# A change to a kernel

A Trainium2 kernel in raw Bass. Each change is traced through the code before it is run; then its result is given, and at the end why.

## The inputs

From the reference program:

~~~python
kernel_name = 'mk_vit_tower_postln_d2_tok_img1024_r4_194d34'
~~~

The reference program's inputs, by name, type and shape:

~~~text
x: float32 [8, 256, 64, 2]
L0_tok_log_dt: float32 [256]
L0_tok_inv_A_real: float32 [256, 64]
L0_tok_A_imag: float32 [256, 64]
L0_tok_B_ri: float32 [256, 64, 2]
L0_attn_Wqkv: float32 [256, 768]
L0_attn_Wout: float32 [256, 256]
L0_attn_head_scales: float32 [8]
L0_attn_head_dirs: float32 [8, 3]
L0_ffn_ln_g: float32 [256]
L0_ffn_ln_b: float32 [256]
L0_ffn_wq: float32 [256, 256]
L0_ffn_wk: float32 [256, 256]
L0_ffn_wv: float32 [256, 256]
L0_ffn_wo: float32 [256, 256]
L0_ffn_gate_w: float32 [8, 256]
L0_ffn_w1: float32 [8, 256, 1024]
L0_ffn_b1: float32 [8, 1024]
L0_ffn_w2: float32 [8, 1024, 256]
L0_ffn_b2: float32 [8, 256]
L1_attn_Wq: float32 [256, 128]
L1_attn_Wk: float32 [256, 128]
L1_attn_Wv: float32 [256, 256]
L1_attn_Wgk1: float32 [256, 16]
L1_attn_Wgk2: float32 [16, 128]
L1_attn_bgk2: float32 [128]
L1_attn_Wg: float32 [256, 256]
L1_attn_Wo: float32 [256, 256]
L1_attn_gw: float32 [64]
L1_ffn_W1: float32 [8, 256, 1024]
L1_ffn_b1: float32 [8, 1024]
L1_ffn_W2: float32 [8, 1024, 256]
L1_ffn_b2: float32 [8, 256]
L1_ffn_Wg: float32 [256, 8]
L1_ffn_bg: float32 [8]
~~~

## The kernel

This version passes the check below. Parts that the changes do not touch are left out, as marked.

~~~python
import numpy as np
from contextlib import ExitStack
import concourse.bass as bass
from concourse import mybir
fp32 = mybir.dt.float32
f32r = mybir.dt.float32r
bf16 = mybir.dt.bfloat16
i32 = mybir.dt.int32
u32 = mybir.dt.uint32
ALU = mybir.AluOpType
ACT = mybir.ActivationFunctionType
AX = mybir.AxisListType
P = 128
B, T, D = 8, 256, 256
# ... lines 15 to 18 left out
class Counted:
    def __init__(self, eng, sem):
        self.eng, self.sem, self.n = eng, sem, 0
    def mark(self, ins):
        self.n += 1
        ins.then_inc(self.sem, 1)
        return ins
    def step(self, ins):
        self.mark(ins)
        self.eng.wait_ge(self.sem, self.n)
    def sync(self):
        if self.n:
            self.eng.wait_ge(self.sem, self.n)
class Weights:
    def __init__(self, nc, ctx, whole, io):
        def sb(name, shape):
            return ctx.enter_context(nc.sbuf_tensor(name, shape, fp32))
        def rows_view(ap):
            return ap.rearrange("(c p) n -> p c n", p=P)
        self.loaded = whole.enter_context(nc.semaphore("weights_loaded"))
# ... lines 39 to 50 left out
        def w_in(dst, src):
            self.loads.append((dst, src))
# ... lines 53 to 57 left out
        for dst, n in ((self.wq1, "wq"), (self.wk1, "wk"), (self.wv1, "wv"), (self.wo1, "wo")):
            w_in(dst[:, :, :], rows_view(io[f"L0_ffn_{n}"]))
# ... lines 60 to 71 left out
def s4_tokens(nc, ctx, whole, x, log_dt, inv_a_real, a_imag, b_ri, h0, ident, xs, weights):
    CH, HF, NB, NA = B, T // P, 64, 4
    HP, NG = P, 4
    GT = HP // NG
    M = CH * NA
    J = P // M
    TI = GT // J
    def sb(name, shape, dt=fp32):
        return ctx.enter_context(nc.sbuf_tensor(name, shape, dt))
    xin = sb("s4_x", [P, HF, CH, N_STATE, 2])
    bin_ = sb("s4_b", [P, HF, N_STATE, 2])
    ea = sb("s4_ea", [P, 2 + HF * N_STATE])
    ex = [sb(f"s4_ex{i}", [P, 2 + HF * N_STATE]) for i in range(3)]
    exi = sb("s4_exi", [P, 2 + HF * N_STATE], i32)
    aim = sb("s4_aim", [P, HF, N_STATE])
    q = [sb(f"s4_q{i}", [P, HF, N_STATE]) for i in range(5)]
    da = sb("s4_da", [P, 2, HF, N_STATE])
    cb = sb("s4_cb", [P, 2, CH, HF, N_STATE])
    ct = [sb(f"s4_ct{i}", [P, HF, CH, N_STATE]) for i in range(2)]
    dat = sb("s4_dat", [P, 2, HP])
    cbt = sb("s4_cbt", [P, 2, CH, HP])
    pw = [sb(f"s4_pw{i}", [P, 2, GT, NB]) for i in range(2)]
    cs = [sb(f"s4_cs{i}", [P, 2, GT, CH, NA]) for i in range(2)]
# ... lines 95 to 104 stand in the diff
    loaded, x_loaded, zeroed, doubled = (sem(f"s4_{n}") for n in ("loaded", "x_loaded", "zeroed", "doubled"))
# ... lines 106 to 111 stand in the diff
    NT = 2 + 2 * CH
    xr, xi = xin[:, :, :, :, 0], xin[:, :, :, :, 1]
    shape = [P, HF, CH, N_STATE]
    br, bi = (bin_[:, :, :, i].unsqueeze(2).to_broadcast(shape) for i in range(2))
    def cb_part(i):
        return cb[:, i].rearrange("p c f n -> p f c n")
    def cmul(v, s, temps, dst, src, d, n):
        shp = [P, GT] + n
        dr, di = d[:, 0, :], d[:, 1, :]
        for _ in n:
            dr, di = dr.unsqueeze(len(dr.shape)), di.unsqueeze(len(di.shape))
        dr, di = dr.to_broadcast(shp), di.to_broadcast(shp)
        size = 1
        for k in n:
            size *= k
        u, w = ([t[:, i, :, 0:size] for i in range(2)] for t in temps)
        if len(n) > 1:
            u = [z.rearrange("p t (a c) -> p t a c", a=n[0]) for z in u]
            w = [z.rearrange("p t (a c) -> p t a c", a=n[0]) for z in w]
        s.mark(v.tensor_tensor(u[0], src[0], dr, ALU.mult))
        s.mark(v.tensor_tensor(w[0], src[1], di, ALU.mult))
        s.mark(v.tensor_tensor(u[1], src[0], di, ALU.mult))
# ... lines 134 to 139 stand in the diff
            sp.dma_start(ea[:, 0:HF], log_dt).then_inc(loaded, 16)
            sp.dma_start(ea[:, HF:].rearrange("p (f n) -> p f n", f=HF),
                         inv_a_real.rearrange("(f p) n -> p f n", p=P)).then_inc(loaded, 16)
            sp.dma_start(aim[:, :, :], a_imag.rearrange("(f p) n -> p f n", p=P)).then_inc(loaded, 16)
            sp.dma_start(bin_[:, :, :, :], b_ri.rearrange("(f p) n r -> p f n r", p=P)).then_inc(loaded, 16)
            for f in range(HF):
                sp.dma_start(xin[:, f].rearrange("p c n r -> p c (n r)"),
                             x[:, f * P:(f + 1) * P].rearrange("c p n r -> p c (n r)")).then_inc(x_loaded, 16)
            for dst, src in weights.loads:
                sp.dma_start(dst, src).then_inc(weights.loaded, 16)
            for n in range(HF * NG):
                g, f = n // HF, n % HF
                sp.wait_ge(copied, n + 1)
                for j in range(J):
                    t0 = f * P + g * GT + j * TI
                    sp.dma_start(h0[t0:t0 + TI].rearrange("t c (a b) -> (c a) t b", b=NB),
                                 out[n % 4][j * M:(j + 1) * M, :, :]).then_inc(stored[n % 4], 16)
            for k in range(4):
                sp.wait_ge(stored[k], 16 * J * NG * HF // 4)
        @block.gpsimd
        def _(pool):
            nc.gpsimd.memset(ident[:, :], 0.0).then_inc(constants, 1)
            pool.wait_ge(constants, 1)
            nc.gpsimd.affine_select(out=ident[:, :], in_=ident[:, :], compare_op=ALU.not_equal, fill=1.0,
                                    base=0, pattern=[[-1, P]], channel_multiplier=1).then_inc(constants, 1)
            g_ = nc.gpsimd
            s = Counted(pool, psteps)
            pool.wait_ge(loaded, 16 * NLOAD)
            g_.tensor_scalar(bin_[:, :, :, :], bin_[:, :, :, :], 2.0, None, ALU.mult).then_inc(doubled, 1)
            pool.wait_ge(doubled, 1)
            pool.wait_ge(x_loaded, 16 * HF)
            s.mark(g_.tensor_tensor(cb_part(0), xr, br, ALU.mult))
            s.step(g_.tensor_tensor(ct[0][:, :, :, :], xi, bi, ALU.mult))
            g_.tensor_tensor(cb_part(0), cb_part(0), ct[0][:, :, :, :], ALU.subtract).then_inc(prepared, 1)
            nc.gpsimd.memset(zero[:, :], 0.0).then_inc(constants, 1)
            pool.wait_ge(constants, 3)
# ... lines 176 to 190 stand in the diff
                     [cg[:, i, :, :, 0:2] for i in range(2)], dk[7][:, :, tok], [CH, 2])
                pool.sem_inc(strides, 1)
            pool.wait_ge(zeroed, 16)
        @block.vector
        def _(dve):
            s = Counted(dve, steps)
            v = nc.vector
            dve.wait_ge(loaded, 16 * NLOAD)
            y, r, kf = ex
# ... lines 200 to 210 left out
            for f in range(HF):
                s.mark(v.tensor_scalar(a[:, f, :], ea[:, HF + f * N_STATE:HF + (f + 1) * N_STATE],
                                       ea[:, f:f + 1], -0.5, ALU.mult, ALU.mult))
                s.mark(v.tensor_scalar(b[:, f, :], aim[:, f, :], ea[:, f:f + 1], 0.5, ALU.mult, ALU.mult))
            s.sync()
            s.mark(v.tensor_tensor(m[:, :, :], b[:, :, :], b[:, :, :], ALU.mult))
            s.step(v.tensor_scalar(dn[:, :, :], a[:, :, :], -1.0, 1.0, ALU.mult, ALU.add))
            s.mark(v.tensor_tensor(dn[:, :, :], dn[:, :, :], dn[:, :, :], ALU.mult))
            s.step(v.tensor_tensor(w[:, :, :], a[:, :, :], a[:, :, :], ALU.mult))
            s.mark(v.tensor_tensor(dn[:, :, :], dn[:, :, :], m[:, :, :], ALU.add))
            s.step(v.tensor_tensor(w[:, :, :], w[:, :, :], m[:, :, :], ALU.add))
            s.mark(v.reciprocal(dn[:, :, :], dn[:, :, :]))
            s.step(v.tensor_scalar(w[:, :, :], w[:, :, :], -1.0, 1.0, ALU.mult, ALU.add))
            s.mark(v.tensor_tensor(da[:, 0, :, :], w[:, :, :], dn[:, :, :], ALU.mult))
            s.mark(v.scalar_tensor_tensor(da[:, 1, :, :], b[:, :, :], 2.0, dn[:, :, :], ALU.mult, ALU.mult))
            dve.wait_ge(doubled, 1)
            dve.wait_ge(x_loaded, 16 * HF)
            s.mark(v.tensor_tensor(cb_part(1), xr, bi, ALU.mult))
            s.step(v.tensor_tensor(ct[1][:, :, :, :], xi, br, ALU.mult))
# ... lines 230 to 253 stand in the diff
            for k in range(5):
                act.wait_ge(transposed, k + 1)
                for i in range(4 if k < 4 else 2):
                    n = 4 * k + i
# ... lines 258 to 278 stand in the diff
            pe.wait_ge(prepared, 2)
            pe.wait_ge(constants, 2)
            for n in range(NT):
                src = cb[:, n // CH, n % CH] if n < 2 * CH else da[:, n - 2 * CH]
                last = nc.tensor.transpose(ps[n // 4][:, (n % 4) * P:(n % 4 + 1) * P],
                                           src.rearrange("p f n -> p (f n)"), ident[:, :])
                if n % 4 == 3 or n == NT - 1:
                    last.then_inc(transposed, 1)
            pe.wait_ge(columns, 5)
# ... lines 288 to 293 stand in the diff
                            t = j * TI + i
                            for f in range(HF):
# ... lines 296 to 302 stand in the diff
class Signals:
    def __init__(self, nc, ctx, prefix):
        self.nc, self.ctx, self.prefix, self.all = nc, ctx, prefix, {}
    def __call__(self, name):
        if name not in self.all:
            self.all[name] = self.ctx.enter_context(self.nc.semaphore(f"{self.prefix}_{name}"))
        return self.all[name]
    def runs(self):
        numbers = sorted(x.num for x in self.all.values())
        starts = [n for n in numbers if n - 1 not in numbers]
# ... lines 313 to 322 left out
NTB = 4
# ... lines 324 to 328 left out
ST_LAG = 5
AV_LAG = ST_LAG + 1
MT_LAG = 1
PT_RING = 6
class Unit:
    def __init__(self, kind, pair, local, index, first):
# ... lines 335 to 345 left out
        self.group = index // 8
        self.third = (2 * pair + self.bb) % 3
        self.ends_group = local % 8 == 7
        self.ends_quad = local % self.quad == self.quad - 1
        self.first = first
class Plan:
# ... lines 352 to 383 left out
    def __init__(self):
        self.units, self.slots = [], []
        self.base, self.start = {}, {}
        work = {"x": [], "a": [], "b": []}
        for item in self.X_ORDER:
# ... lines 389 to 393 left out
            self.base[kind, pair], self.start[kind, pair] = len(self.units), len(self.slots)
            for local in range(0, 16 if kind == "X0" else 64, 2):
                two = [Unit(kind, pair, local + i, len(self.units) + i, self.base[kind, pair]) for i in range(2)]
# ... lines 397 to 400 left out
        for unit in self.units:
            unit.step = quads
            quads += unit.ends_quad
# ... lines 404 to 413 left out
    def needs(self, work):
# ... lines 415 to 418 left out
        for p in range(PAIRS):
# ... lines 420 to 422 left out
            after("X0", p, 7 + AV_LAG + 2, "Y2", p, 0)
            after("X1", p, 31 + AV_LAG + 2, "Y1a", p, 0)
            after("Y2", p - 1, 0, "X0", p, 1 + AV_LAG + 2)
            after("Y1a", p - 1, 0, "X1", p, 1 + AV_LAG + 2)
            if p >= 2:
                after("X0", p - 1 - (p == 2), 7 + ST_LAG, "Y3", p, 1)
                after("X0", p - 1 - (p == 2), 7 + AV_LAG, "Y3", p, 5)
            after("Y1b", p - 3, 24, "Y2", p, 6)
            after("X1", p - 1, 15 + AV_LAG, "Y2", p, 11)
            after("X1", p - 1, 31 + ST_LAG, "Y2s", p, 0)
        after("X0", 1, 7 + AV_LAG, "Y1a", 0, 0)
# ... lines 434 to 492 left out
    def last(self, slot, lag):
        two = self.two(slot, lag)
        return two[1] if two else None
# ... lines 496 to 527 left out
def main_loop(nc, ctx, whole, io, h0, x3, ident, weights):
    plan = Plan()
    uses = BankUses(plan.tickets)
    def sb(name, shape, dt=fp32, c=ctx):
        return c.enter_context(nc.sbuf_tensor(name, shape, dt))
# ... lines 533 to 537 left out
    onesr = sb("onesr", [P, T])
# ... lines 539 to 551 left out
    q1, k1 = sb("q1", [P, 2, 8, T], f32r), sb("k1", [P, 2, 8, T], f32r)
    v1 = sb("v1", [P, 3, 2, D])
    vpad = sb("vpad", [P, 2, 2, 8, 32])
    pt = [sb(f"pt{i}", [P, 2, 2 * T]) for i in range(PT_RING // 2)]
    acc = [sb(f"acc{i}", [P, T]) for i in range(2)]
    mx = sb("mx", [P, 2, 3, 8])
    mx_hl = sb("mx_hl", [P, 2, 2, P], f32r)
    mrow = sb("mrow", [P, 2, T], f32r)
# ... lines 560 to 568 left out
    dr = sb("dr", [P, 2])
    nat = {k: sb("nat_" + k, [P, 2, TOK], f32r) for k in ("q_hi", "q_lo", "k_hi", "k_lo")}
    shared = ExitStack()
    hid = sb("hid", [P, E_IT, FT0, T], fp32, shared)
# ... lines 573 to 579 left out
    scores_ps = ctx.enter_context(nc.psum_tensor("scores_ps", [P, 2, 512], fp32))
    turned_ps = ctx.enter_context(nc.psum_tensor("turned_ps", [P, 2, 512], fp32))
    ps = [scores_ps[:, 0, :], scores_ps[:, 1, :], turned_ps[:, 0, :], turned_ps[:, 1, :]] + \
        [ctx.enter_context(nc.psum_tensor(f"ps{i}", [P, 512], fp32)) for i in range(4, 8)]
    sg = Signals(nc, ctx, "m")
# ... lines 585 to 591 left out
    def half_free(p, bb):
        return plan.base["X1", p - 1] + 32 * (bb + 1) if p else 0
# ... lines 594 to 605 left out
    block = block_ctx.enter_context(nc.Block())
    @block.sync
    def _(sp):
# ... lines 609 to 613 left out
        def load_w(p, i):
# ... lines 615 to 617 left out
            dst, sem, _ = w_slot(p, i)
            name = ("L0_ffn_w1", "L0_ffn_w2")[i % 2]
            sp.dma_start(dst.rearrange("p (c n) -> p c n", n=(F0, D)[i % 2]),
                         rows_view(io[name][E_IT * p + i // 2])).then_inc(sem, 16)
# ... lines 622 to 628 left out
        def x_stream():
            for s in range(len(plan.slots)):
                if s == plan.start["X0", 1] + 7 + AV_LAG:
                    sp.wait_ge(sg("av_done"), plan.base["X0", 1] + 16)
# ... lines 633 to 678 left out
    def _(pool):
# ... lines 680 to 691 left out
        g.affine_select(out=mask_s[:, :], in_=mask_s[:, :], compare_op=ALU.is_ge, fill=NEG,
                        base=0, pattern=[[-1, P]], channel_multiplier=1).then_inc(constants, 1)
        g.affine_select(out=mask_t[:, :], in_=mask_t[:, :], compare_op=ALU.is_ge, fill=NEG,
                        base=0, pattern=[[1, P]], channel_multiplier=-1).then_inc(constants, 1)
        g.affine_select(out=mask_g[:, :], in_=mask_g[:, :], compare_op=ALU.is_ge, fill=0.0,
                        base=0, pattern=[[1, P]], channel_multiplier=-1).then_inc(constants, 1)
# ... lines 698 to 719 left out
    def _(pe):
        mm, tr = nc.tensor.matmul, nc.tensor.transpose
        def x_slot(s):
# ... lines 723 to 733 left out
            if vs:
                if vs[0].index:
                    pe.wait_ge(sg("st_exp"), vs[0].index // 2)
                pe.wait_ge(sg("mrow"), vs[0].group + 1)
# ... lines 738 to 748 left out
            for v in vs:
                if v.causal:
                    mask_blocks(ps[2 + v.index % 2], mask_t, "st_full")
        def scores(u, qb):
            r, bank = slice(u.row, u.row + 32), ps[u.index % 2]
            if u.causal:
                c, qk = u.bb * T, qk0[u.pair]
# ... lines 756 to 759 left out
            last = mm(bank[:, qb * T:(qb + 1) * T], q1[r, u.bb, u.tile, qb * P:(qb + 1) * P],
# ... lines 761 to 763 left out
        def scores_t(v, kt):
            r, bank = slice(v.row, v.row + 32), ps[2 + v.index % 2]
            if v.causal:
                c, qk = v.bb * T, qk0[v.pair]
                mm(bank[:, 0:T] if kt == 0 else bank[:, T:3 * P], qk[r, 1, v.tile, c + kt * P:c + (kt + 1) * P],
                   qk[r, 0, v.tile, c + kt * P:c + T], start=kt == 0, stop=False, skip_group_check=True)
            else:
                mm(bank[:, kt * T:(kt + 1) * T], k1[r, v.bb, v.tile, kt * P:(kt + 1) * P], q1[r, v.bb, v.tile, :],
                   start=kt == 0, stop=False, skip_group_check=True)
        def add_maxima(v):
            r = slice(v.row, v.row + 32)
            bank, rows, which = ps[2 + v.index % 2], mrow[r, v.group % 2, :], pick[r, v.lane, :]
            if v.causal:
                mm(bank[:, 0:T], which, rows, start=False, stop=False, skip_group_check=True)
                mm(bank[:, T:3 * P], which, mrow[r, v.group % 2, P:T], start=False, stop=False, skip_group_check=True)
            else:
                mm(bank[:, :].rearrange("p (k n) -> p k n", k=2), which, rows.unsqueeze(1).to_broadcast([32, 2, T]),
                   start=False, stop=True, skip_group_check=True).then_inc(sg("st_full"), 1)
        def mask_blocks(bank, mask, signal):
            mm(bank[:, :].rearrange("p (b k) -> p b k", b=2)[:, :, 0:P], identb[:, :],
               mask[:, :].unsqueeze(1).to_broadcast([P, 2, P]), start=False, stop=True,
               skip_group_check=True).then_inc(sg(signal), 1)
        norms_asked, rows_asked = [0], [0]
        def maxima_t(group):
            pe.wait_ge(sg("mx_split"), 2 * group + 2)
            if norms_asked[0]:
                pe.wait_ge(sg("norm"), norms_asked[0])
            if rows_asked[0]:
                pe.wait_ge(sg("mrow"), rows_asked[0])
            for qb in range(2):
                last = tr(ps[5][:, T + qb * P:T + (qb + 1) * P], mx_hl[:, group % 2, qb, :].bitcast(fp32), ident[:, :])
            last.then_inc(sg("mt_full"), 1)
            rows_asked[0] = group + 1
        def values(u):
            k = u.step
            if k:
                pe.wait_ge(sg("acc"), k)
            pe.wait_ge(sg("st_exp"), u.index // 2 + 1)
            if not u.causal:
                pe.wait_ge(sg("padded"), pads[u.group])
            elif u.local == 1:
                acted(pe, "v1", u.pair)
            for kt in range(2):
                for i in range(u.quad):
                    w = plan.units[u.index - u.quad + 1 + i]
                    rows = ps[4][i * w.vw:(i + 1) * w.vw]
                    data = pt[w.index // 2 % (PT_RING // 2)][:, w.index % 2, :]
                    if w.causal:
                        last = mm(rows[:, kt * P:T], v0[w.pair][:, 2 * w.bb + kt, w.head, :],
                                  data[:, 0:T] if kt == 0 else data[:, T:3 * P], start=kt == 0, stop=kt == 1)
                    else:
                        last = mm(rows[:, 0:T], vpad[:, (pads[w.group] - 1) % 2, kt, w.n, :],
                                  data[:, kt * T:(kt + 1) * T], start=kt == 0, stop=kt == 1)
            last.then_inc(sg("av_done"), u.quad)
        def outputs_t(u):
# ... lines 819 to 821 left out
            if rows_asked[0]:
                pe.wait_ge(sg("mrow"), rows_asked[0])
            for qb in range(2):
                last = tr(ps[5][:, qb * P:(qb + 1) * P], acc[u.step % 2][:, qb * P:(qb + 1) * P], ident[:, :])
            last.then_inc(sg("o_full"), 1)
            norms_asked[0] = u.step + 1
        pads, n = {}, 0
        for unit in plan.units:
            if not unit.causal and unit.n == 0:
                n += 1
                pads[unit.group] = n
# ... lines 833 to 847 stand in the diff
            if n >= 2:
                side, act, dve = uses.freed[n - 2]
                if act:
                    pe.wait_ge(sg("y_act_" + side), act)
                if dve:
                    pe.wait_ge(sg("y_dve_" + side), dve)
            return ps[6 + n % 2]
        def evicted(name, p):
            side, act, dve = uses.done(name, p)
            if act:
# ... lines 858 to 860 left out
        def transposes(src, name, p):
            for c in range(DC):
                bank = take(f"{name}{c}", p)
                for tb in range(NTB):
                    last = tr(bank[:, tb * P:(tb + 1) * P], src[:, tb, c * P:(c + 1) * P], ident[:, :])
# ... lines 866 to 871 left out
        def tokens(name, p, w, n, side):
# ... lines 873 to 878 left out
        def project(p, name, src, w, side):
            transposes(src, name + "_t", p)
# ... lines 881 to 883 left out
            for n in range(2):
                tokens(f"{name}_{n}", p, w, n, side)
                yield
        def y3(p):
# ... lines 888 to 895 left out
            for n in range(2):
                tokens(f"v{n}", p, wt.wqkv0[:, :, 2 * D:], n, "a")
                yield
        def y2(p):
# ... lines 900 to 911 left out
            for n in range(2):
                tokens(f"w{n}", p, wt.wv1, n, "a")
# ... lines 914 to 916 left out
        def spreading(p, bb):
            for j2 in (0, 2):
                for which in "qk":
                    banks = [take(f"{which}s{bb}{j2 + i}", p) for i in range(2)]
                    for t in range(2):
                        for part in ("_hi", "_lo"):
                            for i in range(2):
                                r = slice(32 * (j2 + i), 32 * (j2 + i) + 32)
                                last = mm(banks[i][:, t * T:(t + 1) * T], spread[which + part][r, :],
                                          nat[which + part][r, t, bb * T:(bb + 1) * T], start=part == "_hi",
# ... lines 927 to 932 left out
        def y1a(p):
# ... lines 934 to 940 left out
            for e in range(E_IT):
                mv_ = [tt["b"][:, c, :].rearrange("p (b k t) -> p k b t", b=2, k=2)[:, e] for c in range(DC)]
                w1, sem, count = w_slot(p, 2 * e)
                w1 = w1.rearrange("p (c n) -> p c n", c=DC)
                pe.wait_ge(sem, count)
                for n in range(4):
                    bank = take(f"up{e}{n}", p)
                    for f in (2 * n, 2 * n + 1):
                        for c in range(DC):
                            last = mm(bank[:, (f % 2) * T:(f % 2 + 1) * T], w1[:, c, f * P:(f + 1) * P], mv_[c],
# ... lines 951 to 953 left out
                w2, sem, count = w_slot(p, 2 * e + 1)
                w2 = w2.rearrange("p (c n) -> p c n", c=FT0)
                pe.wait_ge(sem, count)
# ... lines 957 to 1038 left out
            for stage, p in plan.ORDER["b"]:
                yield from {"Y1a": y1a, "Y1b": y1b}[stage](p)
        pe.wait_ge(ready, 1)
        pe.wait_ge(constants, N_CONST)
        pe.wait_ge(sg("ones_col"), 6)
        pe.wait_ge(sg("b1_in"), 16)
        tr(ps[0][:, 0:8 * FT0], b1r[:, :], ident[0:8 * FT0, 0:8 * FT0]).then_inc(sg("b1_full"), 1)
        plan.weave(x_stream(), a_stream(), b_stream())
    @block.scalar
    def _(act):
# ... lines 1049 to 1066 stand in the diff
                    act.wait_ge(sg("st_full"), v.index + 1)
                    if v.index >= PT_RING:
                        old = plan.units[v.index - PT_RING]
                        act.wait_ge(sg("av_done"), old.index - old.local % old.quad + old.quad)
                    wide = 3 * P if v.causal else 2 * T
                    sc.activation(pt[v.index // 2 % (PT_RING // 2)][:, :, 0:wide], turned_ps[:, :, 0:wide], ACT.Exp)\
                        .then_inc(sg("st_exp"), 1)
                yield
        def full(name, p):
            filled(act, name, p)
            return ps[6 + uses.at[name, p] % 2]
        def turned(name, p, side):
            sc.copy(tt[side][:, 0, :], full(name + "_t0", p)[:, :]).then_inc(sg("y_act_" + side), 1)
# ... lines 1080 to 1082 left out
        def y3(p):
            turned("h", p, "a")
            yield
            if p >= 2:
                act.wait_ge(sg("st_full"), plan.base["X0", p - 1 - (p == 2)] + 16)
            for t in range(2):
                sc.copy(qk0[p][:, 0, t, :], full(f"q{t}", p)[:, :]).then_inc(sg("y_act_a"), 1)
                yield from pause(2)
            if p >= 2:
                act.wait_ge(sg("av_done"), plan.base["X0", p - 1 - (p == 2)] + 16)
            for n in range(2):
                sc.copy(v0[p][:, 2 * n:2 * n + 2, :, 0:32],
                        full(f"v{n}", p)[:, :].rearrange("p (b h d) -> p b h d", b=2, h=8)).then_inc(sg("y_act_a"), 1)
                yield
        def y2(p):
            turned("p0", p, "a")
            yield from pause(6)
            sc.activation(tt["a"][:, 0, :], full("xn_t0", p)[:, :], ACT.Identity, bias=wt.lnb[:, 0:1],
                          scale=wt.lng[:, 0:1]).then_inc(sg("y_act_a"), 1)
            yield
            for n in range(4):
                sc.copy(nat[("q_hi", "k_hi")[n % 2]][:, n // 2, :], full(f"n{n}", p)[:, :]).then_inc(sg("y_act_a"), 1)
                yield
            for n in range(2):
                third = (2 * p + n) % 3
                if 2 * p + n >= 3:
                    q, b = divmod(2 * p + n - 3, 2)
                    act.wait_ge(sg("av_done"), plan.base["X1", q] + 32 * (b + 1))
                sc.copy(v1[:, third, :, :], full(f"w{n}", p)[:, :].rearrange("p (b d) -> p b d", b=2))\
# ... lines 1112 to 1114 left out
        def spreading(p, bb):
            if half_free(p, bb):
                act.wait_ge(sg("st_full"), half_free(p, bb))
            for j in (0, 2):
                for which, dst in (("q", q1), ("k", k1)):
                    sc.copy(dst[:, bb, j::4, :],
# ... lines 1121 to 1125 left out
        def y1a(p):
# ... lines 1127 to 1130 left out
            for e in range(E_IT):
                for n in range(4):
                    if n % 2:
                        for m in (n - 1, n):
                            bank = full(f"up{e}{m}", p)
                            for i in range(2):
                                f = 2 * m + i
                                sc.activation(hid[:, e, f, :], bank[:, i * T:(i + 1) * T], ACT.Gelu,
                                              bias=b1c[:, (E_IT * p + e) * FT0 + f:(E_IT * p + e) * FT0 + f + 1])\
                                    .then_inc(sg("y_act_b"), 1)
                        sc.preload_act_table_set("natural_log_exp_and_others")
                    yield
                yield from pause(4)
        def y1b(p):
# ... lines 1145 to 1147 left out
            sc.copy(u1[:, :], full("u", p)[0:16, :]).then_inc(sg("y_act_b"), 1)
            yield from pause(2)
            for tb in range(NTB):
                bank = full(f"vg{tb}", p)
                sc.copy(vg[:, tb, :], bank[:, 0:D]).then_inc(sg("y_act_b"), 1)
                sc.copy(ob[:, tb, :], bank[:, D:]).then_inc(sg("y_act_b"), 1)
                if tb == 0:
                    act.wait_ge(sg("g_abs"), p + 1)
                    sc.activation(ge, ge, ACT.Exp).then_inc(sg("g_exp"), 1)
                    act.wait_ge(sg("g_exp"), p + 1)
                    sc.activation(ge, ge, ACT.Ln, bias=1.0).then_inc(sg("g_ln"), 1)
                if tb == 3:
                    act.wait_ge(sg("g_sum"), p + 1)
                    sc.activation(ge, gz, ACT.Exp).then_inc(sg("g_decay"), 1)
                    sc.activation(gm, gz, ACT.Exp, scale=-1.0).then_inc(sg("g_decay"), 1)
                    sc.activation(dr[:, :], dr[:, :], ACT.Exp).then_inc(sg("g_decay"), 1)
                yield
            acted(act, "vg3", p)
            sc.activation(yb["b"][:, :, :], ob[:, :, :], ACT.Exp, scale=-1.0).then_inc(sg("g_gate"), 1)
            yield
            act.wait_ge(sg("g_gate"), 3 * p + 1)
            sc.activation(yb["b"][:, :, :], yb["b"][:, :, :], ACT.Ln, bias=1.0).then_inc(sg("g_gate"), 1)
            yield
            act.wait_ge(sg("g_gate"), 3 * p + 2)
            sc.activation(yb["b"][:, :, :], yb["b"][:, :, :], ACT.Exp, scale=-1.0).then_inc(sg("g_gate"), 1)
            sc.copy(kT[:, :, :], full("kt", p)[:, 0:2 * P].rearrange("p (b k) -> p b k", b=2)).then_inc(sg("y_act_b"), 1)
            yield from pause(4)
            for bb in range(2):
                bank = full(f"o{bb}", p)
                sc.activation(tt["b"][:, bb, :], bank[:, :], ACT.Square).then_inc(sg("y_act_b"), 1)
                sc.copy(yb["b"][:, 2 * bb:2 * bb + 2, :], bank[:, :].rearrange("p (b d) -> p b d", b=2))\
# ... lines 1179 to 1190 left out
        sc.preload_act_table_set("natural_log_exp_and_others")
# ... lines 1192 to 1194 left out
        sc.copy(b1c[:, :], ps[0][:, 0:8 * FT0]).then_inc(sg("b1_in_place"), 1)
        plan.weave(x_stream(), a_stream(), b_stream())
    @block.vector
    def _(dve):
# ... lines 1199 to 1203 left out
        for c in range(DC):
# ... lines 1205 to 1207 left out
            s.step(v.tensor_tensor(gp[:, c], wt.dirs[:, :, :],
                                   gq[:, c, :].unsqueeze(2).to_broadcast([P, 8, 3]), ALU.mult))
# ... lines 1210 to 1212 left out
        s.mark(v.tensor_reduce(row_of[:, :], ident[:, :].rearrange("p (j r) -> p r j", j=4), AX.X, ALU.add))
        for k in spread:
            s.mark(v.memset(spread[k][:, :].bitcast(fp32), 0.0))
        s.sync()
        s.mark(v.tensor_tensor(head_rows[:, :], row_of[:, 0:4:2], row_of[:, 1:4:2], ALU.add))
        for k, parts in PARTS.items():
            for part in parts:
                s.mark(v.tensor_copy(spread[k][:, :].rearrange("p (h q d) -> p h q d", h=4, q=4)[:, :, part, :],
                                     row_of[:, :].rearrange("p (h d) -> p h d", h=4)))
        s.sync()
        for i in range(2):
            s.mark(v.tensor_scalar(pick[:, i, :], onesr[:, 0:P], head_rows[:, i:i + 1], None, ALU.mult))
        s.sync()
        dve.sem_inc(ready, 1)
        def x_stream():
            s = Counted(dve, sg("x_steps"))
            def maxima(us):
                u, blocks = us[0], 3 if us[0].causal else 2
                dve.wait_ge(sg("s_full"), u.index + 2)
                v.tensor_reduce(mx[:, u.group % 2, 0:blocks, u.n:u.n + 2].rearrange("p b n -> p n b"),
                                scores_ps[:, :, 0:blocks * (P if u.causal else T)]
                                .rearrange("p n (b k) -> p n b k", b=blocks),
                                AX.X, ALU.max, negate=True).then_inc(sg("s_max"), 1)
            def split(u):
                i = u.group % 2
# ... lines 1238 to 1240 left out
                if u.group >= 2:
                    dve.wait_ge(sg("mt_full"), u.group - 1)
                for b in range(2):
                    rows = mx_hl[:, i, b, :].rearrange("p (g r) -> p r g", g=4)
                    raw = mx[:, i, b, :].rearrange("p (e g) -> p e g", e=2)
                    s.mark(v.tensor_copy(rows[:, 0:4:2], raw))
                s.sync()
                for b in range(2):
                    rows = mx_hl[:, i, b, :].rearrange("p (g r) -> p r g", g=4)
                    raw = mx[:, i, b, :].rearrange("p (e g) -> p e g", e=2)
                    v.tensor_tensor(rows[:, 1:5:2], raw, rows[:, 0:4:2].bitcast(fp32), ALU.subtract)\
                        .then_inc(sg("mx_split"), 1)
            def normalise(u):
# ... lines 1254 to 1260 left out
                v.tensor_tensor(heads_out[u.kind][:, 2 * u.bb:2 * u.bb + 2, h * u.dim:(h + q) * u.dim]
                                .rearrange("p b (h d) -> p b h d", h=q), o[:, :, :, 0:u.dim],
                                rc[:, 0:2 * q].rearrange("p (b h) -> p b h", b=2).unsqueeze(3)
                                .to_broadcast([P, 2, q, u.dim]), ALU.mult).then_inc(sg("norm"), 1)
            for t in range(len(plan.slots)):
                us = plan.two(t, 0)
                if us:
                    maxima(us)
                    if us[1].ends_group:
                        split(us[1])
                u = plan.last(t, AV_LAG + 2)
                if u and u.ends_quad:
# ... lines 1273 to 1283 left out
        def normalised(side, dst, root):
            for tb in range(NTB):
                s.mark(v.tensor_scalar(dst[:, tb, :], yb[side][:, tb, :], mv[side][:, tb, 0:1], root[:, tb:tb + 1],
                                       ALU.subtract, ALU.mult))
            s.sync()
        def moments(side):
            s.sync()
            for tb in range(NTB):
                s.mark(v.bn_aggr(mv[side][:, tb, :], stats[side][:, tb, :]))
# ... lines 1293 to 1296 left out
        def statistics(side, blocks):
            for tb in blocks:
                s.mark(v.bn_stats(stats[side][:, tb, :], yb[side][:, tb, :]))
# ... lines 1300 to 1306 left out
        def signal(name):
            s.sync()
            dve.sem_inc(sg(name), 1)
        def y3(p):
            turned("h", p, "a")
            yield
            if p >= 2:
                dve.wait_ge(sg("st_full"), plan.base["X0", p - 1 - (p == 2)] + 16)
# ... lines 1315 to 1319 left out
        def y2(p):
# ... lines 1321 to 1344 left out
            for n in range(4):
                w, bank = "qk"[n % 2], full(f"n{n}", p)
                acted(dve, f"n{n}", p)
                v.tensor_tensor(nat[w + "_lo"][:, n // 2, :], bank[:, :], nat[w + "_hi"][:, n // 2, :].bitcast(fp32),
                                ALU.subtract).then_inc(sg("y_dve_a"), 1)
# ... lines 1350 to 1352 left out
        def spreading(p, bb):
            if half_free(p, bb):
                dve.wait_ge(sg("st_full"), half_free(p, bb))
            for j in (1, 3):
                for which, dst in (("q", q1), ("k", k1)):
                    v.tensor_copy(dst[:, bb, j::4, :],
# ... lines 1359 to 1363 left out
        def y1a(p):
# ... lines 1365 to 1367 left out
            for n in range(2):
                add_projection("p1", p, n, h, False, "b")
                if n:
                    dve.sem_inc(sg("xf"), 1)
# ... lines 1372 to 1375 left out
            for e in range(E_IT):
                for n in range(4):
                    if n == 0:
                        for bb in range(2):
                            s.mark(v.tensor_tensor(h[:, 2 * bb + e, :], h[:, 2 * bb + e, :], b2b[:, e, :], ALU.add))
                        s.sync()
                        if e:
                            dve.sem_inc(sg("b2_used"), 1)
# ... lines 1384 to 1391 left out
        def y1b(p):
# ... lines 1393 to 1404 left out
            s.mark(v.tensor_scalar(gm, gz, 0.0, None, ALU.min))
# ... lines 1406 to 1410 left out
            s.step(v.tensor_tensor(gm, gm, ge, ALU.subtract))
            s.step(v.tensor_scalar(gm, gm, 1 / 16.0, None, ALU.mult))
            for bb in range(2):
                s.mark(v.tensor_tensor_scan(gG[:, bb * T:(bb + 1) * T], onesr[:, :], gm[:, bb * T:(bb + 1) * T],
# ... lines 1415 to 1418 left out
            for tb in range(NTB):
                s.mark(v.tensor_scalar(gz[:, tb * P:(tb + 1) * P], gG[:, tb * P:(tb + 1) * P], mid[tb], None,
                                       ALU.subtract))
            for bb in range(2):
                s.mark(v.tensor_tensor(dr[:, bb:bb + 1], mid[2 * bb + 1], mid[2 * bb], ALU.subtract))
# ... lines 1424 to 1435 left out
            for h2 in range(NHG // 2):
                for h_ in (2 * h2, 2 * h2 + 1):
                    v.tensor_tensor(g4[:, h_, :].rearrange("p (b t) -> p b t", b=NTB),
                                    full(f"at{h_}", p)[:, :].rearrange("p (b t) -> p b t", b=NTB),
                                    mask_g[:, :].unsqueeze(1).to_broadcast([P, NTB, P]), ALU.mult)\
# ... lines 1441 to 1443 left out
            for bb in range(2):
                for h_ in range(NHG):
                    r = slice(h_ * DK, (h_ + 1) * DK)
                    v.tensor_scalar(sd[r, bb, h_ * DV:(h_ + 1) * DV], bank[r, bb * D + h_ * DV:bb * D + (h_ + 1) * DV],
                                    dr[r, bb:bb + 1], None, ALU.mult).then_inc(sg("y_dve_b"), 1)
            yield
            s.step(v.tensor_tensor(ob[:, :, :].rearrange("p t (h d) -> p (t h) d", d=DV),
                                   ob[:, :, :].rearrange("p t (h d) -> p (t h) d", d=DV),
                                   wt.gwb[:, :].unsqueeze(1).to_broadcast([P, NTB * NHG, DV]), ALU.mult))
# ... lines 1453 to 1461 left out
            s.step(v.tensor_tensor(yb["b"][:, :, :].rearrange("p t (h d) -> p (t h) d", d=DV),
                                   yb["b"][:, :, :].rearrange("p t (h d) -> p (t h) d", d=DV),
                                   rs["b"][1][:, :].unsqueeze(2).to_broadcast([P, NTB * NHG, DV]), ALU.mult))
# ... lines 1465 to 1486 left out
def expert_mixture(nc, ctx, io, x3, xs, ys, out, ident):
    NTB = B * T // P
    E, F = 8, 1024
    FT = F // P
    GRP, NG = 4, NTB // 4
# ... lines 1492 to 1496 left out
    def sb(name, shape, dt=fp32):
        return ctx.enter_context(nc.sbuf_tensor(name, shape, dt))
    sg = Signals(nc, ctx, "x")
# ... lines 1500 to 1511 left out
    before, ones = sb("x_before", [P, P]), sb("x_ones", [P, P])
    lo, pr, eq, oh1, oh2, both, sa, sc_ = (sb(f"x_{n}", [P, NTB, E])
                                          for n in ("lo", "pr", "eq", "oh1", "oh2", "both", "sa", "sc"))
# ... lines 1515 to 1522 left out
    ps = [ctx.enter_context(nc.psum_tensor(f"x_ps{i}", [P, 512], fp32)) for i in range(8)]
    with nc.Block() as block:
        @block.sync
        def _(sp):
            for g in range(NG):
# ... lines 1528 to 1548 left out
            for g in range(NG):
# ... lines 1550 to 1552 left out
            sp.wait_ge(sg("stored"), 16 * NG)
        @block.gpsimd
        def _(pool):
            g = nc.gpsimd
            g.iota(rank[:, :], pattern=[[1, E]], base=-E, channel_multiplier=0,
                   allow_small_or_imprecise_dtypes=True).then_inc(sg("constants"), 1)
            g.iota(tile_no[:, :, :], pattern=[[1, TILES], [0, E]], base=0, channel_multiplier=0,
# ... lines 1560 to 1562 left out
            g.affine_select(out=before[:, :], in_=ones[:, :], compare_op=ALU.is_ge, fill=0.0, base=-1,
                            pattern=[[1, P]], channel_multiplier=-1).then_inc(sg("constants"), 1)
            pool.wait_ge(sg("slots"), 1)
            for g_ in range(NG):
                pool.wait_ge(sg(f"x_in{g_}"), 16)
# ... lines 1568 to 1581 left out
        def _(pe):
# ... lines 1583 to 1605 left out
            for g in range(NG):
                if g + 1 < NG:
# ... lines 1608 to 1656 left out
        def _(act):
            sc = nc.scalar
            for g in range(NG):
# ... lines 1660 to 1662 left out
                sc.copy(xTr[:, g % 2, 0, :], ps[g % 2 * 2][:, :]).then_inc(sg("xT0"), 1)
            act.wait_ge(sg("b1_full"), 1)
            sc.copy(b1c[:, :], ps[6][:, 0:E * FT]).then_inc(sg("b1"), 1)
            act.wait_ge(sg("shifted"), 1)
            sc.activation(pr[:, :, :], lo[:, :, :], ACT.Exp).then_inc(sg("exps"), 1)
            act.wait_ge(sg("two"), 1)
            sc.activation(dd[:, :], m2[:, :], ACT.Exp).then_inc(sg("exps"), 1)
            def rows_in(i):
# ... lines 1671 to 1673 left out
                sc.copy(xtT[:, i % 2, :, :], ps[6 + i % 2][:, 0:D].rearrange("p (c t) -> p c t", c=DC))\
# ... lines 1675 to 1690 left out
        def _(dve):
# ... lines 1692 to 1703 left out
            dve.wait_ge(sg("scores_full"), NG)
# ... lines 1705 to 1707 left out
            v.tensor_tensor(lo[:, :, :], lo[:, :, :], over(m1[:, :]), ALU.subtract).then_inc(sg("shifted"), 1)
# ... lines 1709 to 1723 left out
            v.tensor_tensor(both[:, :, :], oh1[:, :, :], oh2[:, :, :], ALU.add).then_inc(sg("both"), 1)
            v.tensor_tensor(m2[:, :], m2[:, :], m1[:, :], ALU.subtract).then_inc(sg("two"), 1)
# ... lines 1726 to 1733 left out
            src, dst = sa, sc_
            for d in (1, 2, 4, 8):
                s.mark(v.tensor_copy(dst[:, 0:d, :], src[:, 0:d, :]))
                s.step(v.tensor_tensor(dst[:, d:, :], src[:, d:, :], src[:, 0:NTB - d, :], ALU.add))
                src, dst = dst, src
# ... lines 1739 to 1778 left out
            for tb in range(1, NTB, 2):
# ... lines 1780 to 1787 left out
                dve.sem_inc(sg("combined"), 2)
                for t in two:
                    s.mark(v.bn_stats(stats[:, t, :], acc[:, t, :]))
                if tb % GRP == GRP - 1:
# ... lines 1792 to 1799 left out
                    for k in range(g.start, g.stop):
                        v.tensor_scalar(acc[:, k, :], acc[:, k, :], mv[:, k, 0:1], rs[1][:, k % GRP:k % GRP + 1],
                                        ALU.subtract, ALU.mult).then_inc(sg("normed"), 1)
# ... lines 1803 to 1838 left out
~~~

## The check

Each version is built for the chip and then run in the instruction-level simulator with its race detector on. The run must end, and the outputs must be finite and agree with the reference within bounds. A version can fail by a data race, a semaphore race, a deadlock, NaN or inf, wrong values, a read of memory that it has not written, or a refusal by the build. The simulator fills memory that was never written with NaN and refuses most reads of bytes that still belong to an earlier tile. The race detector takes semaphore waits and drains, with what follows from them, as order. Queue order serves between TensorE's matmuls and transposes, except in the row-tile case below; on another engine it does not order a compute instruction's write after an earlier compute instruction's read, whatever the distance. It also counts as data races, when nothing orders them, two engines on one PSUM bank and 32-partition quadrant, reads included; two matmuls from different row tiles of one tiling mode into one bank and quadrant; and two Pool instructions in which different Q7 cores both read or both write the same 16 partitions, the cores being counted from each operand's start partition. A wait on an engine's compute instruction covers its earlier compute instructions. Most reads of SBUF or PSUM bytes last written under another tensor's name are refused, padding included.

## Change 1, to the kernel above

~~~diff
--- before.py
+++ after.py
@@ -95,10 +95,16 @@
     csn = [sb(f"s4_csn{i}", [P, GT, CH, NA]) for i in range(2)]
     dk = [sb(f"s4_dk{i}", [P, 2, HP]) for i in range(8)]
     dk2 = sb("s4_sq", [P, HP])
-    t1, t2 = sb("s4_t1", [P, 2, GT, NB // 2]), sb("s4_t2", [P, 2, GT, NB // 2])
+    t1 = sb("s4_t1", [P, 2, GT * NB // 2])
+    N8 = 8
+    p8 = sb("s4_p8", [P, 2, HP, N8])
     pt1, pt2 = sb("s4_pt1", [P, 2, GT, 2 * CH]), sb("s4_pt2", [P, 2, GT, 2 * CH])
     out = [sb(f"s4_out{i}", [P, TI, NB]) for i in range(4)]
-    ps = [ctx.enter_context(nc.psum_tensor(f"s4_ps{i}", [P, 512], fp32)) for i in range(8)]
+    ps = [ctx.enter_context(nc.psum_tensor(f"s4_ps{i}", [P, 512], fp32)) for i in range(5)]
+    second = ctx.enter_context(nc.psum_tensor("s4_second", [P, 1024], fp32))
+    ps_out = ps[3:5]
+    def factor(k):
+        return ps[k // 2][:, k % 2 * 2 * HP:(k % 2 + 1) * 2 * HP].rearrange("p (i t) -> p i t", i=2)
     def sem(n):
         return whole.enter_context(nc.semaphore(n))
     zero = sb("s4_zero", [P, D])
@@ -106,6 +112,8 @@
     prepared, transposed, columns = sem("s4_prepared"), sem("s4_transposed"), sem("s4_columns")
     squares, powers, strides, negated = (sem(f"s4_{n}") for n in ("squares", "powers", "strides", "negated"))
     banks_full, copied = sem("s4_banks_full"), sem("s4_copied")
+    factors, eighths, heads_in = sem("s4_factors"), sem("s4_eighths"), sem("s4_heads_in")
+    firsts = sem("s4_firsts")
     stored = [sem(f"s4_stored{i}") for i in range(4)]
     steps, psteps, constants = sem("s4_steps"), sem("s4_psteps"), sem("s4_constants")
     NLOAD = 4
@@ -134,6 +142,17 @@
         s.step(v.tensor_tensor(w[1], src[1], dr, ALU.mult))
         s.mark(v.tensor_tensor(dst[0], u[0], w[0], ALU.subtract))
         s.step(v.tensor_tensor(dst[1], u[1], w[1], ALU.add))
+    def powers_of(v, s, dst, src, d, tokens, n):
+        shp = [P, tokens, n]
+        dr, di = (d[:, i, :].unsqueeze(2).to_broadcast(shp) for i in range(2))
+        u = [t1[:, i, 0:tokens * n].rearrange("p (t n) -> p t n", n=n) for i in range(2)]
+        w = second[:, 0:tokens * n].rearrange("p (t n) -> p t n", n=n)
+        s.mark(v.tensor_tensor(u[0], src[0], dr, ALU.mult))
+        s.mark(v.tensor_tensor(u[1], src[0], di, ALU.mult))
+        s.step(v.tensor_tensor(w, src[1], di, ALU.mult))
+        s.step(v.tensor_tensor(dst[0], u[0], w, ALU.subtract))
+        s.step(v.tensor_tensor(w, src[1], dr, ALU.mult))
+        s.step(v.tensor_tensor(dst[1], u[1], w, ALU.add))
     with nc.Block() as block:
         @block.sync
         def _(sp):
@@ -176,15 +195,13 @@
             rows = xs.shape[0] // P
             pool.dma_start(xs.rearrange("(p r) d -> p r d", p=P),
                            zero[:, :].unsqueeze(1).to_broadcast([P, rows, D])).then_inc(zeroed, 16)
-            pool.wait_ge(columns, 5)
-            pool.wait_ge(squares, 1)
+            pool.wait_ge(squares, 8)
             for g in range(NG):
                 cg, tok = cs[g % 2], slice(g * GT, (g + 1) * GT)
                 if g >= 2:
                     pool.wait_ge(banks_full, g - 1)
                     pool.wait_ge(negated, g - 1)
-                for i in range(2):
-                    s.step(g_.tensor_copy(cg[:, i, :, :, 0], cbt[:, i, :, tok].rearrange("p c t -> p t c")))
+                pool.wait_ge(firsts, 2 * (g + 1))
                 cmul(g_, s, (pt1, pt2), [cg[:, i, :, :, 1] for i in range(2)], [cg[:, i, :, :, 0] for i in range(2)],
                      dk[6][:, :, tok], [CH])
                 cmul(g_, s, (pt1, pt2), [cg[:, i, :, :, 2:4] for i in range(2)],
@@ -230,24 +247,34 @@
             s.step(v.tensor_tensor(cb_part(1), cb_part(1), ct[1][:, :, :, :], ALU.add))
             dve.sem_inc(prepared, 1)
             dve.wait_ge(columns, 5)
+            s.mark(v.memset(p8[:, 0, :, 0:1], 1.0))
+            s.mark(v.memset(p8[:, 1, :, 0:1], 0.0))
             s.step(v.tensor_copy(dk[0][:, :, :], dat[:, :, :]))
+            dve.sem_inc(squares, 1)
             for k in range(7):
                 cur, nxt = dk[k], dk[k + 1]
                 s.mark(v.tensor_tensor(dk2[:, :], cur[:, 1, :], cur[:, 1, :], ALU.mult))
                 s.step(v.tensor_tensor(nxt[:, 0, :], cur[:, 0, :], cur[:, 0, :], ALU.mult))
                 s.mark(v.tensor_tensor(nxt[:, 0, :], nxt[:, 0, :], dk2[:, :], ALU.subtract))
                 s.step(v.scalar_tensor_tensor(nxt[:, 1, :], cur[:, 0, :], 2.0, cur[:, 1, :], ALU.mult, ALU.mult))
-            dve.sem_inc(squares, 1)
+                dve.sem_inc(squares, 1)
+            for k in range(3):
+                n = 1 << k
+                dve.wait_ge(factors, k + 1)
+                powers_of(v, s, [p8[:, i, :, n:2 * n] for i in range(2)], [p8[:, i, :, 0:n] for i in range(2)], factor(k),
+                          HP, n)
+            dve.sem_inc(eighths, 1)
+            dve.wait_ge(factors, 6)
             for g in range(NG):
-                pg = pw[g % 2]
+                pg, tok = pw[g % 2], slice(g * GT, (g + 1) * GT)
                 if g >= 2:
                     dve.wait_ge(banks_full, g - 1)
-                s.mark(v.memset(pg[:, 0, :, 0:1], 1.0))
-                s.step(v.memset(pg[:, 1, :, 0:1], 0.0))
-                for k in range(6):
+                for k in range(3, 6):
                     n = 1 << k
-                    cmul(v, s, (t1, t2), [pg[:, i, :, n:2 * n] for i in range(2)],
-                         [pg[:, i, :, 0:n] for i in range(2)], dk[k][:, :, g * GT:(g + 1) * GT], [n])
+                    if k == 4:
+                        dve.wait_ge(heads_in, g + 1)
+                    base = [p8[:, i, tok, :] if k == 3 else pg[:, i, :, 0:n] for i in range(2)]
+                    powers_of(v, s, [pg[:, i, :, n:2 * n] for i in range(2)], base, factor(k)[:, :, tok], GT, n)
                 dve.sem_inc(powers, 1)
         @block.scalar
         def _(act):
@@ -258,21 +285,43 @@
                     dst = cbt[:, n // CH, n % CH, :] if n < 2 * CH else dat[:, n - 2 * CH, :]
                     last = nc.scalar.copy(dst, ps[k][:, i * P:(i + 1) * P])
                 last.then_inc(columns, 1)
+            for k in range(6):
+                act.wait_ge(squares, k + 1)
+                nc.scalar.copy(factor(k), dk[k][:, :, :]).then_inc(factors, 1)
+            def first_columns(g):
+                if g >= 2:
+                    act.wait_ge(banks_full, g - 1)
+                for i in range(2):
+                    nc.scalar.copy(cs[g % 2][:, i, :, :, 0],
+                                   cbt[:, i, :, g * GT:(g + 1) * GT].rearrange("p c t -> p t c")).then_inc(firsts, 1)
+            def first_powers(g):
+                if g >= 2:
+                    act.wait_ge(banks_full, g - 1)
+                nc.scalar.copy(pw[g % 2][:, :, :, 0:N8], p8[:, :, g * GT:(g + 1) * GT, :]).then_inc(heads_in, 1)
             def negate(g):
                 act.wait_ge(strides, g + 1)
                 if g >= 2:
                     act.wait_ge(banks_full, g - 1)
                 nc.scalar.mul(csn[g % 2][:, :, :, :], cs[g % 2][:, 1], -1.0).then_inc(negated, 1)
+            act.wait_ge(columns, 5)
+            for g in range(2):
+                first_columns(g)
+            act.wait_ge(eighths, 1)
+            for g in range(2):
+                first_powers(g)
             negate(0)
             for g in range(NG):
                 if g + 1 < NG:
                     negate(g + 1)
                 act.wait_ge(banks_full, g + 1)
+                if g + 2 < NG:
+                    first_columns(g + 2)
+                    first_powers(g + 2)
                 for f in range(HF):
                     n = HF * g + f
                     if n >= 4:
                         act.wait_ge(stored[n % 4], 16 * J * (n // 4))
-                    nc.scalar.copy(out[n % 4][:, :, :], ps[n][:, :].rearrange("p (t b) -> p t b", b=NB))\
+                    nc.scalar.copy(out[n % 4][:, :, :], ps_out[f][:, :].rearrange("p (t b) -> p t b", b=NB))\
                         .then_inc(copied, 1)
         @block.tensor
         def _(pe):
@@ -288,6 +337,8 @@
             for g in range(NG):
                 pe.wait_ge(powers, g + 1)
                 pe.wait_ge(negated, g + 1)
+                if g:
+                    pe.wait_ge(copied, HF * g)
                 for i in range(TI):
                     for part in range(2):
                         for j in range(J):
@@ -296,7 +347,7 @@
                                 rows = slice(64 * f, 64 * f + 64)
                                 lhs = csn[g % 2][rows, t] if part else cs[g % 2][rows, 0, t]
                                 last = nc.tensor.matmul(
-                                    ps[HF * g + f][j * M:(j + 1) * M, i * NB:(i + 1) * NB],
+                                    ps_out[f][j * M:(j + 1) * M, i * NB:(i + 1) * NB],
                                     lhs.rearrange("p c a -> p (c a)"), pw[g % 2][rows, part, t, :],
                                     start=part == 0, stop=part == 1)
                 last.then_inc(banks_full, 1)
@@ -833,15 +884,15 @@
         def x_stream():
             for s in range(len(plan.slots)):
                 x_slot(s)
-                u = plan.last(s, AV_LAG)
-                if u and u.ends_quad:
-                    values(u)
                 u = plan.last(s, MT_LAG)
                 if u and u.ends_group:
                     maxima_t(u.group)
                 u = plan.last(s, AV_LAG + 2)
                 if u and u.ends_quad:
                     outputs_t(u)
+                u = plan.last(s, AV_LAG)
+                if u and u.ends_quad:
+                    values(u)
                 yield
         def take(name, p):
             n = uses.at[name, p]
@@ -1049,18 +1100,18 @@
         sc = nc.scalar
         def x_stream():
             for s in range(len(plan.slots)):
+                u = plan.last(s, MT_LAG)
+                if u and u.ends_group:
+                    act.wait_ge(sg("mt_full"), u.group + 1)
+                    if u.group >= 2:
+                        act.wait_ge(sg("st_full"), 8 * (u.group - 1))
+                    sc.copy(mrow[:, u.group % 2, :], ps[5][:, T:]).then_inc(sg("mrow"), 1)
                 u = plan.last(s, AV_LAG + 1)
                 if u and u.ends_quad:
                     act.wait_ge(sg("av_done"), u.index + 1)
                     if u.step >= 2:
                         act.wait_ge(sg("o_full"), u.step - 1)
                     sc.copy(acc[u.step % 2][:, :], ps[4][:, 0:T]).then_inc(sg("acc"), 1)
-                u = plan.last(s, MT_LAG)
-                if u and u.ends_group:
-                    act.wait_ge(sg("mt_full"), u.group + 1)
-                    if u.group >= 2:
-                        act.wait_ge(sg("st_full"), 8 * (u.group - 1))
-                    sc.copy(mrow[:, u.group % 2, :], ps[5][:, T:]).then_inc(sg("mrow"), 1)
                 vs = plan.two(s, ST_LAG)
                 if vs:
                     v = vs[1]
~~~

### Trace

1. Hunks in order.
 - Buffers: `t1`, `t2` become `t1` [P, 2, 1024]; new `p8` [P, 2, 128, 8]; `ps` drops to 5 banks; new `second` [P, 1024]; `ps_out = ps[3:5]`; `factor(k)` is a 256-column half of `ps[k // 2]`.
 - Semaphores `factors`, `eighths`, `heads_in`, `firsts`.
 - New helper `powers_of`, using `t1` and `second`.
 - Pool: `squares` threshold 8, `columns` wait and own copies removed, `firsts` wait added.
 - Vector: `p8` memsets, `squares` counted per power, three `powers_of` on `p8`, then k = 3..5 per group.
 - Scalar: six copies into `factor(k)`, `first_columns`, `first_powers`; output copies read `ps_out[f]`.
 - TensorE: `copied` wait, output in `ps_out[f]`.
 - Main loop: TensorE `values` moved last; ScalarE `mrow` copy moved before the `acc` copy.

2. PSUM sizes and shapes. Five 2 KiB banks plus 4 KiB is 7 of 8 banks. `factor(0)` is `ps[0]` columns 0:256, `factor(1)` is `ps[0]` 256:512, `factor(2)` and `factor(3)` are in `ps[1]`, `factor(4)` and `factor(5)` in `ps[2]`. In `powers_of`, the largest early size is 128*4 = 512 and the largest later size is 32*32 = 1024, which fits `t1` and `second`. Each tensor_tensor has at most one PSUM input: `src[0]` with `dr`, `u[0]` with `w`. The Trainium skill's PSUM page limits VectorE to one PSUM tensor input, and all are fp32, so the operands are legal.

3. Are banks 0 to 4 free of the transposes when reused? ScalarE writes `factor(0)` after `act.wait_ge(squares, 1)`. The DVE increments that after `dve.wait_ge(columns, 5)`, which covers the transpose copies of all five banks. TensorE has `pe.wait_ge(columns, 5)` before its output matmuls. Closed.

4. Squares counts. DVE increments once after `dk[0]` and 7 times in the loop, total 8. Pool waits 8 before reading `dk[6]` and `dk[7]`. ScalarE copy k waits k + 1, so `dk[k]` has landed: `s.step` precedes each `sem_inc`. Pool no longer reads `cbt`, so losing its `columns` wait costs nothing.

5. Can ScalarE's factor writes meet DVE's factor reads in one bank?
 ScalarE: `for k in range(6): act.wait_ge(squares, k + 1); nc.scalar.copy(factor(k), dk[k][:, :, :]).then_inc(factors, 1)`.
 DVE: after the whole squares loop, `for k in range(3): dve.wait_ge(factors, k + 1); powers_of(..., factor(k), HP, n)`.
 First trip, k = 0: DVE waits factors >= 1, which covers only the write of `factor(0)`. It then reads `factor(0)`, bank `ps[0]` columns 0:256, all four quadrants. ScalarE's second copy writes `factor(1)`, the same bank, columns 256:512, gated only by squares >= 2. That increment precedes the DVE read, and no ScalarE wait between these copies covers a `powers_of`. In the other direction, the DVE learns of that write only at `dve.wait_ge(factors, 2)`, on trip k = 1, after the trip-0 reads.
 So the write of `factor(1)` and the read of `factor(0)` have no order either way.

6. Does another wait give the missing order? `squares` reaches 8 before the DVE starts, but it is signalled by the DVE, and says nothing about ScalarE's progress. `steps` is the DVE's own. `eighths` is awaited by ScalarE only after the six copies. Nothing closes the pair.
 Trip k = 1 waits factors >= 2, so bank 0 is then complete. Trip k = 2 waits factors >= 3 and reads `factor(2)` in `ps[1]`, while `factor(3)`, fourth copy, writes `ps[1]`: the same fault again. After the loop `dve.wait_ge(factors, 6)` covers the groups.
 In time ScalarE probably finishes during the long squaring chain, but a likely duration is not a wait. The PSUM page says disjoint columns of one bank and quadrant still collide.

7. `cs` and `pw` rings. First columns for g = 0, 1 give firsts = 4; Pool g = 0 waits 2, g = 1 waits 4. In ScalarE's g = 0 loop, after banks_full 1, `first_columns(2)` gives 6, which Pool g = 2 awaits. At g = 1 it gives 8 for Pool g = 3. The overwrite of `cs[0]` comes after banks_full 1, which follows negated 1 and strides 1, so Pool and TensorE reads are over.
 `first_powers(2)` also follows banks_full 1; DVE g = 2 waits heads_in 3 at k = 4, and at k = 3 it reads `p8` and writes columns 8:16, disjoint from 0:8. Closed.

8. Deadlock over groups. ScalarE g = 0: `negate(1)` needs strides 2, needing firsts 4, already issued. banks_full 1 needs powers 1 and negated 1. TensorE g = 1 needs copied 2, given at the end of ScalarE's g = 0 loop, before its wait for banks_full 2. The last, TensorE g = 3, needs copied 6, given at g = 2. No cycle.

9. Output banks. f = 0 and f = 1 lie in different row tiles and go to `ps_out[0]` and `ps_out[1]`, so the row tiles never share a bank. `pe.wait_ge(copied, HF * g)` orders each reuse after ScalarE's read. Each start at part 0 is followed by part 1 on the same columns before the next i in that bank and quadrant, so accumulation survives.

10. Main loop. In a slot TensorE now runs `maxima_t`, `outputs_t`, `values`; ScalarE runs `mrow` then `acc`. `maxima_t` waits norm for earlier outputs only. `mrow` waits that slot's mt_full and older st_full. `outputs_t` is for lag 8, whose acc copy came at lag 7, one slot earlier. `values` may wait on the preceding quad's acc, which ScalarE reaches after `mrow`, already served by `maxima_t`. No cycle in the printed lines. Bank `ps[5]` keeps its norm and mrow waits. The opening wait of `outputs_t` is left out.

11. Weighing. The unordered pair of step 5 holds whatever the timing, since between ScalarE and the DVE the detector accepts only waits and drains, with what follows from them, as order, and it comes in the first stage of the kernel, before the main loop. It comes from packing two factors per bank with a wait that covers only one. The other traced places close. The forecast is a data race: ScalarE writing `factor(1)` against the DVE reading `factor(0)` in bank `ps[0]`.

Verdict before the run: it fails with a data race (chance of passing: 10 in 100).

### Result

The version failed with a data race.

~~~text
PsumBankConflict: PSUM bank conflict (core 0): DVE READ(s4_ps0) and the earlier Activation WRITE(s4_ps0) both use PSUM bank 0, partitions 0-31, and nothing orders them: the earlier instruction is Activation instruction #20 and engine DVE is only synchronized with Activation instructions through #19.
Prior Instruction I-525 : ACT TensorCopy wait:S[s4_squares]>=2 out=[dt.float32@s4_ps0_set+256:[[512, 128], [1, 256]]] in=[dt.float32@s4_dk1_set:[[256, 128], [1, 256]]]  update:S[s4_factors]++1
Current Instruction I-333 : DVE TensorTensor wait:S[s4_factors]>=1 out=[dt.float32@s4_t1_set:[[2048, 128], [1, 128]]] in=[dt.float32@s4_p8_set:[[2048, 128], [8, 128]], dt.float32@s4_ps0_set:[[512, 128], [1, 128]]] op=AluOpType.mult  update:S[s4_steps]++1
~~~

## Trying a fix

Step 5 found it. Activation instruction #20 is I-525, the `factor(1)` copy at `s4_ps0_set+256`; I-333, the DVE read of `factor(0)`, waits `s4_factors` >= 1 and so covers only #19. The wait must count both writers of a bank; step 6's `factor(2)` trip needs likewise.

~~~diff
--- before.py
+++ after.py
@@ -261,5 +261,5 @@
             for k in range(3):
                 n = 1 << k
-                dve.wait_ge(factors, k + 1)
+                dve.wait_ge(factors, k // 2 * 2 + 2)
                 powers_of(v, s, [p8[:, i, :, n:2 * n] for i in range(2)], [p8[:, i, :, 0:n] for i in range(2)], factor(k),
                           HP, n)
~~~

The thresholds become 2, 2 and 4, so both copies into `ps[0]`, then both into `ps[1]`, land before the DVE reads that bank; the existing wait for 6 covers `ps[2]`. No cycle arises: the six copies need only `squares`, which reaches 8 before this loop. No space or count of increments changes. The remaining risk is a later fault the first one hid, in the group rings or the reordered main loop, whose opening waits are partly left out. Chance of passing: 86 in 100.

The patched version passed the check.

The run confirms that a wait covering both writers of a bank removes the race, and that no later fault in the group rings or the reordered main loop shows in the check; the patched version was not run on a chip. The patch cures the fault with no more order than needed. It gives up only the overlap of the second copy into a bank with the first read there.

## Why change 1 failed

A wait on one compute instruction of a producer engine orders a reader after that instruction and the engine's earlier compute instructions, not after the producer's next write, and between two engines PSUM order is owed per bank and 32-partition quadrant, not per column. Before the change the printed powers code read the squares from `dk` in SBUF, so the DVE and ScalarE shared no bank there.

The Trainium skill's PSUM page reports that overlapping VectorE and ScalarE accesses to one bank and quadrant raise an error on trn2, disjoint columns included. A chip is thus harmed if the two overlap. The long squaring chain before the read makes that unlikely, but no wait excludes it (not run).

The trace in hindsight. The forecast was right, and step 5 decided it by taking the bank, not the columns, as the unit of the hazard. Step 6 ruled out `squares`, `steps` and `eighths` as the missing order and named the second instance in `ps[1]` at k = 2; the patched version removes it too, since its wait there is 4. Step 10 rests partly on left-out lines, as the opening wait of `outputs_t` is not printed. The trace closed the group rings in steps 7 and 8 and found no cycle in the printed lines of the main-loop reordering; the patched version keeps both, so the simulator's check accepts them.

To carry over. When two engines access one PSUM bank and 32-partition quadrant, check that a wait orders each pair of their accesses, in one direction or the other, disjoint columns and reads included. For a reader of packed values this means that each write to the bank and quadrant, also to columns it does not read, is either covered by the reader's wait or itself waits for the read.
